# A change to a kernel

A Trainium2 kernel in raw Bass for eight cores. Each change is traced through the code before it is run; then its result is given, and at the end why.

## The inputs

From the reference program:

~~~python
kernel_name = 'mk_recurrent_d1_jaxref_1024_bf49bd'
def setup_inputs(seed: int = 0):
    np.random.seed(seed)
    _w = jnp.asarray
    def _L0_attn_setup():
        import jax, jax.numpy as jnp
        import numpy as np
        EPS = float(np.finfo(np.float32).eps)
        SEQ_LEN = 2048
        NUM_HEADS = 16
        DIM_EMB = 1024
        DIM_HEAD = DIM_EMB // NUM_HEADS
        DIM_K = DIM_EMB
        BATCH = 2
        def cosine_positional_encoding(seq_len, dim):
            idx = jnp.arange(seq_len, dtype=jnp.float32)
            scale = 1.0 / (10000.0 ** (jnp.arange(0, dim, 2, dtype=jnp.float32) / dim) + EPS)
            ang = idx[:, None] * scale[None, :]
            return jnp.stack([jnp.sin(ang), jnp.cos(ang)], axis=-1).reshape(seq_len, dim)
        key = jax.random.key(seed)
        ks = jax.random.split(key, 5)
        s = DIM_EMB ** (-0.5)
        return {'x': jax.random.normal(ks[0], (BATCH, SEQ_LEN, DIM_EMB), dtype=jnp.float32), 'Wq': jax.random.normal(ks[1], (DIM_EMB, DIM_EMB), dtype=jnp.float32) * s, 'Wk': jax.random.normal(ks[2], (DIM_EMB, DIM_EMB), dtype=jnp.float32) * s, 'Wv': jax.random.normal(ks[3], (DIM_EMB, DIM_EMB), dtype=jnp.float32) * s, 'Wo': jax.random.normal(ks[4], (DIM_EMB, DIM_EMB), dtype=jnp.float32) * s}
    _L0_attn_in = _L0_attn_setup()
    def _L0_ffn_setup():
        import jax, jax.numpy as jnp
        import numpy as np
        DIM = 1024
        HIDDEN = 3072
        SCALE = 1.0 / 127.0
        def _dequant(w_int, dtype):
            return w_int.astype(dtype) * jnp.asarray(SCALE, dtype)
        key = jax.random.key(seed)
        k_x, k_g, k_u, k_d = jax.random.split(key, 4)
        x = jax.random.normal(k_x, (4, 2048, DIM), dtype=jnp.float32)
        w_gate = jax.random.randint(k_g, (HIDDEN, DIM), -127, 128, dtype=jnp.int32)
        w_up = jax.random.randint(k_u, (HIDDEN, DIM), -127, 128, dtype=jnp.int32)
        w_down = jax.random.randint(k_d, (DIM, HIDDEN), -127, 128, dtype=jnp.int32)
        return {'x': x, 'w_gate': w_gate, 'w_up': w_up, 'w_down': w_down}
    _L0_ffn_in = _L0_ffn_setup()
    _d = {
        "L0_attn_x": _L0_attn_in["x"],
        "L0_attn_Wq": _L0_attn_in["Wq"],
        "L0_attn_Wk": _L0_attn_in["Wk"],
        "L0_attn_Wv": _L0_attn_in["Wv"],
        "L0_attn_Wo": _L0_attn_in["Wo"],
        "L0_ffn_w_gate": _L0_ffn_in["w_gate"],
        "L0_ffn_w_up": _L0_ffn_in["w_up"],
        "L0_ffn_w_down": _L0_ffn_in["w_down"],
    }
    _x0 = _d["L0_attn_x"]
    _d["L0_attn_x"] = jax.random.normal(jax.random.fold_in(jax.random.key(seed), 1), (4, 4096, 1024), dtype=_x0.dtype)
    del _x0
    return _d
~~~

## The kernel

This version passes the check below. Parts that the changes do not touch are left out, as marked.

~~~python
import math
import numpy as np
import ml_dtypes
from contextlib import ExitStack
import concourse.bass as bass
import concourse.mybir as mybir
from concourse.bass_utils import run_bass_kernel_spmd
F32 = mybir.dt.float32
BF16 = mybir.dt.bfloat16
I32 = mybir.dt.int32
AF = mybir.ActivationFunctionType
ALU = mybir.AluOpType
AX = mybir.AxisListType
NB, S, E, NP, HID = 4, 4096, 1024, 8, 3072
EC = E // 128
HC = HID // 128
OWN = S // 2
NT = S // 128
OT = OWN // 128
NJ = 4
SM = 1.0 / math.sqrt(E)
SCLAMP = 1280.0
CG = 0.25 / 127.0 ** 3
NCORES = 2 * NB
def core_rows(t):
    tiles = np.arange(NT)
    rows = (tiles[:, None] * 128 + np.arange(128)[None, :])
    return rows[t::2].reshape(-1), rows[1 - t::2].reshape(-1)
def pos_table():
    EPS = float(np.finfo(np.float32).eps)
# ... lines 31 to 36 left out
    pos = pos_table()
    def columns(w, n):
        return w.reshape(EC, 128, E // n, n).transpose(2, 1, 0, 3)
    def hidden(w):
        return w.reshape(HC, 128, EC, 128).transpose(0, 3, 2, 1)
# ... lines 42 to 44 left out
        wqk=np.ascontiguousarray(np.stack([columns(Wk, 128), columns(Wq, 128)], axis=2)
                                 ).reshape(NP, 128, 2 * E),
        wv=np.ascontiguousarray(columns(Wv, 256)).reshape(NP // 2, 128, 2 * E),
        wo=np.ascontiguousarray(Wo),
# ... lines 49 to 77 left out
STEP = [(p, j, i, pieces) for p in range(NP) for j in range(NJ)
        for i, pieces in enumerate(block_steps(j))]
LEN = [len(block_steps(j)) for j in range(NJ)]
PAIR = sum(LEN)
NSTEP = len(STEP)
NBATCH = NSTEP // 2
PB = PAIR // 2
def is_first(k):
    return STEP[k][2] == 0
def is_last(k):
    return STEP[k][2] == LEN[STEP[k][1]] - 1
def block_of(k):
    return NJ * STEP[k][0] + STEP[k][1]
def masks_of(k):
    return [x for x in STEP[k][3] if x[4] is not None]
MASKED_BY = np.cumsum([len(masks_of(k)) for k in range(NSTEP)]).tolist()
def pair_pieces(p, v_units):
    kq = [("k", p, g) for g in range(8)] + [("q", p, g) for g in range(NJ)]
    v_units = list(v_units)
    out, owed = [], None
    for i, u in enumerate(kq):
        out += [[(u, 0)], [(u, 1)]]
        if owed:
            out[-1].append((owed, None))
        owed = ("n", p, i // 4) if i % 4 == 3 else None
        if v_units:
            out.append([(v_units.pop(0), None)])
            if owed:
                out[-1].append((owed, None))
                owed = None
    if owed:
        out.append([(owed, None)])
    out.append([(u, None) for u in v_units[:1]] + [(("b", p, 0), None)])
    out += [[(u, None)] for u in v_units[1:]]
    return out
MORE = [3, 5, 11, 20, 22, 30]
LESS = [0, 7, 13, 17, 25, 29, 31, 33]
FIRST = pair_pieces(0, [("v", 0, c) for c in range(NT)])
FILL = [[] for _ in range(NBATCH)]
for _p in range(NP - 1):
    _v = [("v", _p // 2 + 1, c) for c in range(16 * (_p % 2), 16 * (_p % 2) + 16)] if _p < 6 else []
    _pieces = pair_pieces(_p + 1, _v)
    _slots = sorted(list(range(PB)) + MORE) if _v else [b for b in range(PB) if b not in LESS]
    for _b, _piece in zip(_slots, _pieces, strict=True):
        FILL[PB * _p + _b] += _piece
for _q, _at in ((0, 7), (1, 15), (2, 24)):
    for _e in range(EC if _q < 2 else EC - 3):
        FILL[PB * (NP - 1) + _at + _e].append((("o", _q, _e), None))
LATE = [(("o", 2, _e), None) for _e in range(EC - 3, EC)]
END = [(("o", 3, _e), None) for _e in range(EC)]
UNIT = {}
for _piece in FIRST + FILL + [LATE, END]:
    for _u, _half in _piece:
        if _half in (None, 1):
            UNIT[_u] = len(UNIT)
def kq_ready(p):
    return 1 + max(UNIT[("k", p, 7)], UNIT[("q", p, NJ - 1)])
def v_ready(p):
    return 1 + UNIT[("v", p // 2, NT - 1)]
GU = ([(0, 0), (1, 0)] + [(0, 1), (1, 1), (2, 0), (2, 1)]
      + [(0, 2), (1, 2), (2, 2), (3, 0), (3, 1), (3, 2)] + [(h, 3) for h in range(4)]
      + [(h, q) for h in range(4, HC) for q in range(4)])
GU_AT = {hq: u for u, hq in enumerate(GU)}
LN_OWN = {0: 1, 2: 2, 6: 3}
LN_AT = {g: 18 + 16 * (g - 4) for g in range(4, 8)}
def stats_after(u):
    return [4 * g + u - a for g, a in LN_AT.items() if 0 <= u - a < 4]
def norm_after(u):
    return [4 * g + u - a - 5 for g, a in LN_AT.items() if 0 <= u - a - 5 < 4]
def turn_after(u):
    return [4 * g + u - a - 6 for g, a in LN_AT.items() if 0 <= u - a - 6 < 4]
def build_program():
    nc = bass.Bass("TRN2", target_bir_lowering=False)
    d = {}
    for name, shape, dt in (
# ... lines 153 to 157 left out
        d[name] = nc.dram_tensor(name, shape, dt, kind="ExternalInput").ap()
    d["out_t"] = nc.dram_tensor("out_t", [E, OWN], F32, kind="ExternalOutput").ap()
    gsp = nc.dram_tensor("g_spill", [E, OWN], F32, kind="Internal").ap()
# ... lines 161 to 163 left out
    BASE = 16512
    XN, H = 0, 65536
    TA, WR, XR, NB_, SMALL = 163840, 172032, 188416, 204800, 208896
    def at(name, offset, shape, dt=BF16):
        return nc.alloc_sbuf_tensor_at(name, [128] + shape, dt, offset=BASE + offset)
    def halves(t, n):
        return t[:].rearrange("p (a b) -> p a b", a=n)
# ... lines 171 to 180 left out
    ao = halves(at("ao", H, [NP * OWN]), NP)
    kk = [at(f"kk{i}", H + 32768 + 8192 * i, [S]) for i in range(2)]
    qq = [at(f"qq{i}", H + 49152 + 4096 * i, [OWN]) for i in range(2)]
    ex = [at(f"ex{i}", H + 57344 + 2048 * i, [1024]) for i in range(4)]
    vv = [halves(at(f"vv{i}", a, [NT * 192]), NT)
          for i, a in enumerate((H + 65536, H + 77824, WR, H + 94208))]
    wv = [at(f"wv{i}", a, [2 * E]) for i, a in enumerate((WR + 12288, H + 90112))]
    pos = at("pos", XR, [S])
    avs = [at(f"avs{i}", XR + 8192 + 2048 * i, [512], F32) for i in range(2)]
    rs = at("rs", XR + 12288, [512], F32)
    sq = [at(f"sq{i}", a, [512]) for i, a in enumerate(
        (XR + 14336, XR + 15360, SMALL + 1376, SMALL + 2400))]
    wqk = at("wqk_s", NB_, [2 * E])
    wo = halves(at("wo_s", XN, [EC * E]), EC)
# ... lines 195 to 210 left out
    def x_tile(n):
        return xo[n] if n < OT else xr[n % 4]
    def xb_tile(n):
        return xb_own[n % 8] if n < OT else xb_oth[n % 2]
    def xn_group(g):
        return xn[g // 4][:, :, (g % 4) * 512:(g % 4 + 1) * 512]
    def xn_tile(n):
        return xn[n // OT][:, :, (n % OT) * 128:(n % OT + 1) * 128]
    with ExitStack() as top:
        e = top.enter_context
        def sem(name):
            return e(nc.semaphore(name))
        def sems(name, n):
            return [sem(f"{name}{i}") for i in range(n)]
        sc = [e(nc.psum_tensor(f"sc{i}", [128, 1024], F32)) for i in range(2)]
        av = [e(nc.psum_tensor(f"av{i}", [128, 512], F32)) for i in range(2)]
        pf = [e(nc.psum_tensor(f"pf{i}", [128, 512], F32)) for i in range(2)]
# ... lines 228 to 239 left out
        down_done, tanh2_done, g_done = sem("down_done"), sem("tanh2_done"), sem("g_done")
        g_spilled = sems("g_spilled", 2)
        pos_landed, wqk_landed, wv_landed = sem("pos_landed"), sem("wqk_landed"), sems("wv_landed", 2)
        ones_set, wo_landed = sem("ones_set"), sem("wo_landed")
        fill_full, fill_read, sq_done = sem("fill_full"), sem("fill_read"), sem("sq_done")
        spread_done, kall_done, bias_min = sem("spread_done"), sem("kall_done"), sem("bias_min")
        bias_ready = sem("bias_ready")
        sc_done, exp_done, masked, av_done = (sem("sc_done"), sem("exp_done"), sem("masked"),
                                              sem("av_done"))
        av_read, ln_done, rs_done, ao_done = (sem("av_read"), sem("ln_done"), sem("rs_done"),
                                              sem("ao_done"))
        g_landed, xt_landed = sems("g_landed", 8), sems("xt_landed", 8)
        gated, out_ready, out_stored = sem("gated"), sem("out_ready"), sems("out_stored", 8)
        def down_of(v):
            return gate[v % 3]
        def out_unit(i):
            q, ec = i // EC, i % EC
            return slice(ec * 128, (ec + 1) * 128), slice(q * 512, (q + 1) * 512)
        with nc.Block("all") as block:
            @block.sync
            def _(sync):
                sync.dma_start(out=ident[:], in_=d["ident"]).then_inc(ident_landed, 16)
                for n in range(NT):
                    if n >= OT + 4:
                        sync.wait_ge(xn_done, n - 3)
                    landed = x_landed[n] if n < OT else xr_landed[n % 4]
                    sync.dma_start(out=x_tile(n)[:], in_=x_rows[n]).then_inc(landed, 16)
                for v in range(4 * EC):
                    rows, cols = slice(v // 4 * 128, v // 4 * 128 + 128), slice(v % 4 * 512, v % 4 * 512 + 512)
                    sync.wait_ge(g_done, v + 1)
                    sync.dma_start(out=gsp[rows, cols], in_=ag[v % 2][:]).then_inc(g_spilled[v % 2], 16)
                def load(i):
                    rows, cols = out_unit(i)
                    sync.dma_start(out=gs[i % 8][:], in_=gsp[rows, cols]).then_inc(g_landed[i % 8], 16)
                    sync.dma_start(out=xs[i % 8][:], in_=d["x_t"][rows, cols]).then_inc(xt_landed[i % 8], 16)
                for par in range(2):
                    sync.wait_ge(g_spilled[par], 16 * 2 * EC)
                sync.wait_ge(fill_full, kq_ready(NP - 1))
                for i in range(8):
                    load(i)
                for i in range(4 * EC):
                    rows, cols = out_unit(i)
                    sync.wait_ge(out_ready, i + 1)
                    sync.dma_start(out=d["out_t"][rows, cols], in_=os_[i % 8][:]
                                   ).then_inc(out_stored[i % 8], 16)
                    if i + 8 < 4 * EC:
                        load(i + 8)
                for i in range(8):
                    sync.wait_ge(out_stored[i], 16 * EC // 2)
            @block.gpsimd
            def _(gpsimd):
                def hidden_done(hc):
                    gpsimd.wait_ge(up_done, 1 + max(GU_AT[hc, q] for q in range(4)))
                def scale_of(g, tile=None):
                    cols = slice(0, 4) if tile is None else slice(tile, tile + 1)
                    gpsimd.wait_ge(var_done, g + 4 if tile is None else tile + 1)
                    gpsimd.tensor_tensor(rstd[g % 2][:, cols], var[g % 2][:, cols], powers[:, cols], ALU.pow
                                         ).then_inc(rstd_done, 1)
                gpsimd.dma_start(out=wgu[0][:], in_=d["wgu"][0]).then_inc(wgu_landed[0], 16)
                gpsimd.memset(powers[:], -0.5).then_inc(powers_set, 1)
                gpsimd.wait_ge(powers_set, 1)
                for n in range(4):
                    scale_of(0, n)
                for hc in range(1, HC):
                    if hc >= 4:
                        hidden_done(hc - 4)
                    else:
                        gpsimd.wait_ge(x_landed[4 * hc - 1], 16)
                    gpsimd.dma_start(out=wgu[hc % 4][:], in_=d["wgu"][hc]).then_inc(wgu_landed[hc % 4], 16)
                    if hc < 4:
                        scale_of(hc)
                    if hc in (8, 12, 16, 20):
                        scale_of(hc // 4 + 2)
                    if hc == 21:
                        gpsimd.wait_ge(xn_done, NT)
                        gpsimd.dma_start(out=pos[:], in_=d["pos"]).then_inc(pos_landed, 16)
                        gpsimd.wait_ge(turn_done, NT)
                        gpsimd.dma_start(out=wqk[:], in_=d["wqk"][0]).then_inc(wqk_landed, 16)
                for ec in range(EC):
                    if ec < 2:
                        hidden_done(HC - 3 + ec)
                    else:
                        gpsimd.wait_ge(down_done, 4 * (ec - 1))
                    gpsimd.dma_start(out=wd[ec % 2][:], in_=d["wd"][ec]).then_inc(wd_landed[ec % 2], 16)
                    if ec == 1:
                        hidden_done(HC - 1)
                        gpsimd.dma_start(out=wv[0][:], in_=d["wv"][0]).then_inc(wv_landed[0], 16)
                gpsimd.wait_ge(down_done, 4 * EC)
                gpsimd.dma_start(out=wv[1][:], in_=d["wv"][1]).then_inc(wv_landed[1], 16)
                for i in range(4):
                    if i == 3:
                        for par in range(2):
                            gpsimd.wait_ge(g_spilled[par], 16 * 2 * EC)
                    gpsimd.memset(vv[i][:, :, 64:128], 1.0).then_inc(ones_set, 1)
                for p in range(1, NP):
                    gpsimd.wait_ge(fill_full, kq_ready(p - 1))
                    gpsimd.dma_start(out=wqk[:], in_=d["wqk"][p]).then_inc(wqk_landed, 16)
                    if p in (1, 3):
                        duo = (p + 3) // 2
                        gpsimd.wait_ge(fill_full, 1 + UNIT["v", duo - 2, NT - 1])
                        gpsimd.dma_start(out=wv[duo % 2][:], in_=d["wv"][duo]).then_inc(wv_landed[duo % 2], 16)
                gpsimd.wait_ge(fill_full, kq_ready(NP - 1))
                gpsimd.dma_start(out=wo, in_=wo_rows).then_inc(wo_landed, 16)
            @block.tensor
            def _(tensor):
# ... lines 345 to 376 left out
                for v in range(4 * EC):
# ... lines 378 to 384 left out
                    for hc in range(HC):
                        mm = tensor.matmul(down_of(v), wd[ec % 2][:, hc * 128:(hc + 1) * 128],
                                           h[:, hc, q * 512:(q + 1) * 512],
                                           start=(hc == 0), stop=(hc == HC - 1))
                    mm.then_inc(down_done, 1)
                def fill(unit, half):
                    n = UNIT[unit]
                    dst = pf[n % 2]
                    if half in (None, 0) and n >= 2:
                        tensor.wait_ge(fill_read, n - 1)
                    if unit[0] in ("k", "q"):
                        _, p, g = unit
                        if half == 0:
                            if n == 0:
                                tensor.wait_ge(turn_read, NT)
                            tensor.wait_ge(wqk_landed, 16 * (p + 1))
                        first = 0 if unit[0] == "k" else E
                        for ec in range(4 * half, 4 * half + 4):
                            mm = tensor.matmul(dst[:], wqk[:, first + ec * 128:first + (ec + 1) * 128],
                                               xn_group(g)[:, ec, :], start=(ec == 0), stop=(ec == EC - 1))
                        if half == 1:
                            mm.then_inc(fill_full, 1)
                    elif unit[0] == "v":
                        _, duo, c = unit
                        tensor.wait_ge(wv_landed[duo % 2], 16 * (duo // 2 + 1))
                        for ec in range(EC):
                            mm = tensor.matmul(dst[:, 0:256], xn_tile(c)[:, ec, :],
                                               wv[duo % 2][:, ec * 256:(ec + 1) * 256],
                                               start=(ec == 0), stop=(ec == EC - 1))
                        mm.then_inc(fill_full, 1)
                    elif unit[0] == "n":
                        _, p, i = unit
                        tensor.wait_ge(consts_landed, 48)
                        tensor.wait_ge(sq_done, 12 * p + 4 * i + 4)
                        for g in range(4):
                            mm = tensor.matmul(dst[32 * g:32 * g + 32, :], ones[:, 0:32], sq[g][:],
                                               start=True, stop=True)
                        mm.then_inc(fill_full, 1)
                    elif unit[0] == "b":
                        tensor.wait_ge(spread_done, unit[1] + 1)
                        tensor.matmul(dst[:, 0:12], ones[:], spread[:], start=True, stop=True
                                      ).then_inc(fill_full, 1)
                    else:
                        _, q, ec = unit
                        tensor.wait_ge(wo_landed, 16)
                        tensor.wait_ge(ao_done, NJ * (NP - 1) + q + 1)
                        for rc in range(NP):
                            mm = tensor.matmul(dst[:], wo[:, rc, ec * 128:(ec + 1) * 128],
                                               ao[:, rc, q * 512:(q + 1) * 512],
                                               start=(rc == 0), stop=(rc == NP - 1))
                        mm.then_inc(fill_full, 1)
                def scores(k):
                    p, j, i, pieces = STEP[k]
                    if i == 0 and j == 0:
                        tensor.wait_ge(fill_read, kq_ready(p))
                    if k >= 2:
                        tensor.wait_ge(exp_done, k - 1)
                    for slot, q0, w, c0, _ in pieces:
                        for hd in range(2):
                            mm = tensor.matmul(sc[k % 2][:, hd * 512 + c0:hd * 512 + c0 + w],
                                               kk[p % 2][hd * 64:(hd + 1) * 64, slot * 128:(slot + 1) * 128],
                                               qq[p % 2][hd * 64:(hd + 1) * 64,
                                                         j * 512 + q0:j * 512 + q0 + w],
                                               start=True, stop=True)
                    mm.then_inc(sc_done, 1)
                def values(k):
                    p, j, i, pieces = STEP[k]
                    if is_first(k):
                        if j == 0:
                            tensor.wait_ge(fill_read, v_ready(p))
                            tensor.wait_ge(ones_set, min(4, 2 * (p // 2) + 2))
                        if block_of(k) >= 1:
                            tensor.wait_ge(av_read, 2 * block_of(k))
                    tensor.wait_ge(exp_done, k + 1)
                    if masks_of(k):
                        tensor.wait_ge(masked, MASKED_BY[k])
                    for piece in pieces:
                        slot, q0, w, c0, _ = piece
                        for hd in range(2):
                            mm = tensor.matmul(av[hd][:, q0:q0 + w],
                                               vv[p % 4][:, slot, hd * 64:hd * 64 + 128],
                                               ex[k % 4][:, hd * 512 + c0:hd * 512 + c0 + w],
                                               start=is_first(k), stop=is_last(k) and piece is pieces[-1])
                    mm.then_inc(av_done, 1)
                for piece in FIRST:
                    for unit, half in piece:
                        fill(unit, half)
                for b in range(NBATCH):
                    scores(2 * b)
                    scores(2 * b + 1)
                    early = b >= 1 and is_last(2 * b - 2)
                    if early:
                        values(2 * b - 2)
                    for unit, half in FILL[b]:
                        fill(unit, half)
                    if b >= 1:
                        if not early:
                            values(2 * b - 2)
                        values(2 * b - 1)
                values(NSTEP - 2)
                values(NSTEP - 1)
                for unit, half in LATE + END:
                    fill(unit, half)
            @block.scalar
            def _(scalar):
                def turned_out(n):
                    scalar.wait_ge(turn_done, n + 1)
                    scalar.copy(xn_tile(n), turned[n % 2].rearrange("p (ec t) -> p ec t", ec=EC)
                                ).then_inc(turn_read, 1)
                scalar.wait_ge(x_landed[3], 16)
                scalar.dma_start(out=ones[:], in_=d["ones"]).then_inc(consts_landed, 16)
                scalar.dma_start(out=masks[:], in_=d["masks"]).then_inc(consts_landed, 16)
# ... lines 497 to 511 left out
                for v in range(4 * EC):
                    scalar.wait_ge(down_done, v + 1)
                    if v < 2:
                        scalar.wait_ge(silu_done, len(GU))
                    else:
                        scalar.wait_ge(g_done, v - 1)
                    scalar.activation(tg[v % 2][:], down_of(v), AF.Tanh, scale=CG).then_inc(tanh2_done, 1)
                def log_sum(blk, hd):
                    if hd == 0:
                        scalar.wait_ge(av_read, 2 * (blk + 1))
                        if blk >= 1:
                            scalar.wait_ge(ao_done, blk)
                        scalar.activation(rs[0:64, :], avs[0][64:128, :], AF.Ln).then_inc(ln_done, 1)
                    else:
                        scalar.activation(rs[64:128, :], avs[1][0:64, :], AF.Ln).then_inc(ln_done, 1)
                def reciprocal(blk):
                    scalar.wait_ge(ln_done, 2 * (blk + 1))
                    scalar.activation(rs[:], rs[:], AF.Exp, scale=-1.0).then_inc(rs_done, 1)
                for k in range(NSTEP):
                    p, j, i, _ = STEP[k]
                    if i == 0 and j == 0:
                        scalar.wait_ge(bias_ready, p + 1)
                    scalar.wait_ge(sc_done, k + 1)
                    if k >= 4:
                        scalar.wait_ge(av_done, k - 3)
# ... lines 537 to 551 left out
            def _(vector):
                def stats(n):
# ... lines 554 to 565 left out
                    if n < 4:
                        vector.wait_ge(stats_done, n + 1)
                        vector.tensor_scalar(var[g][:, i:i + 1], mv[g][:, 2 * i + 1:2 * i + 2], 1e-5, None,
                                             ALU.add).then_inc(var_done, 1)
                    elif i == 3:
                        vector.wait_ge(stats_done, n + 1)
                        vector.tensor_scalar(var[g][:], mv[g][:].rearrange("p (i two) -> p i two", two=2)[:, :, 1],
                                             1e-5, None, ALU.add).then_inc(var_done, 1)
                def normalise(n):
                    g, i = n // 4, n % 4
                    vector.wait_ge(rstd_done, n + 1 if g == 0 else g + 4)
                    if 8 <= n < OT:
                        vector.wait_ge(turn_done, n - 7)
# ... lines 579 to 583 left out
                def own_group(g):
                    for n in range(4 * g, 4 * g + 4):
                        stats(n)
                    for n in range(4 * g, 4 * g + 4):
                        normalise(n)
# ... lines 589 to 593 left out
                for u in range(len(GU)):
# ... lines 595 to 598 left out
                    vector.scalar_tensor_tensor(ag[u % 2][:], tg[u % 2][:], 1.0, gate[u % 3],
                                                ALU.add, ALU.mult).then_inc(silu_done, 1)
                    vector.wait_ge(up_done, u + 1)
                    vector.wait_ge(silu_done, u + 1)
                    vector.tensor_tensor(h[:, hc, q * 512:(q + 1) * 512], ag[u % 2][:], up[u % 3],
                                         ALU.mult).then_inc(h_done, 1)
                    for n in stats_after(u):
                        stats(n)
                    for n in norm_after(u):
                        normalise(n)
                for v in range(4 * EC):
                    vector.wait_ge(tanh2_done, v + 1)
                    if v >= 2:
                        vector.wait_ge(g_spilled[v % 2], 16 * (v // 2))
                    else:
                        vector.wait_ge(h_done, len(GU))
                    vector.scalar_tensor_tensor(ag[v % 2][:], tg[v % 2][:], 1.0, down_of(v),
                                                ALU.add, ALU.mult).then_inc(g_done, 1)
                def fill(unit):
                    n = UNIT[unit]
                    src = pf[n % 2]
                    if unit[0] in ("k", "q"):
                        kind, p, g = unit
                        dst = (kk if kind == "k" else qq)[p % 2][:, g * 512:(g + 1) * 512]
                        if n == 0:
                            vector.wait_ge(pos_landed, 16)
                        if p >= 2 and g == 0:
                            vector.wait_ge(sc_done, PAIR * (p - 1))
                        vector.wait_ge(fill_full, n + 1)
                        vector.tensor_tensor(dst, src[:], pos[:, g * 512:(g + 1) * 512], ALU.add
                                             ).then_inc(fill_read, 1)
                        vector.wait_ge(fill_read, n + 1)
                        if g % 4 == 0 and (kind, p, g) != ("k", 0, 0):
                            before = {"q": ("n", p, 1), "k": ("n", p, 0) if g else ("n", p - 1, 2)}[kind]
                            vector.wait_ge(fill_full, UNIT[before] + 1)
                        vector.tensor_tensor(sq[g % 4][:], dst, dst, ALU.mult).then_inc(sq_done, 1)
                    elif unit[0] == "v":
                        _, duo, c = unit
                        if c == 0 and duo >= 2:
                            vector.wait_ge(av_done, PAIR * 2 * (duo - 1))
                        if c == 0 and duo == 1:
                            for par in range(2):
                                vector.wait_ge(g_spilled[par], 16 * 2 * EC)
                        vector.wait_ge(fill_full, n + 1)
                        for i in range(2):
                            op = vector.tensor_copy(
                                vv[(2 * duo + i) % 4][:, c, :].rearrange("p (a b) -> p a b", a=3)[:, 0:3:2, :],
                                src[:, i * 128:(i + 1) * 128].rearrange("p (a b) -> p a b", a=2))
                        op.then_inc(fill_read, 1)
                    elif unit[0] == "n":
                        _, p, i = unit
                        vector.wait_ge(fill_full, n + 1)
                        vector.reduce_max(norm[:, i:i + 1], src[:], axis=AX.X).then_inc(fill_read, 1)
                        if i == 2:
                            vector.wait_ge(fill_read, n + 1)
                            for c in range(3):
                                op = vector.tensor_scalar(spread[:, 4 * c:4 * c + 4], sel[:], norm[:, c:c + 1],
                                                          None, ALU.mult)
                            op.then_inc(spread_done, 1)
                    elif unit[0] == "b":
                        p = unit[1]
                        vector.wait_ge(fill_full, n + 1)
                        vector.reduce_max(kall[:], src[:, 0:8], axis=AX.X).then_inc(kall_done, 1)
                        b = bias[:, NJ * p:NJ * (p + 1)]
                        vector.wait_ge(kall_done, p + 1)
                        vector.tensor_scalar(b, src[:, 8:12], kall[:, 0:1], 0.5, ALU.add, ALU.mult
                                             ).then_inc(fill_read, 1)
                        vector.wait_ge(fill_read, n + 1)
                        vector.tensor_scalar(b, b, SCLAMP, -SM, ALU.min, ALU.mult).then_inc(bias_min, 1)
                        vector.wait_ge(bias_min, p + 1)
                        vector.tensor_scalar(b, b, 12.0, None, ALU.add).then_inc(bias_ready, 1)
                    else:
                        _, q, ec = unit
                        i = EC * q + ec
                        vector.wait_ge(g_landed[i % 8], 16 * (i // 8 + 1))
                        vector.wait_ge(fill_full, n + 1)
                        if i >= 8:
                            vector.wait_ge(out_stored[i % 8], 16 * (i // 8))
                        vector.scalar_tensor_tensor(os_[i % 8][:], src[:], CG, gs[i % 8][:],
                                                    ALU.mult, ALU.mult).then_inc(fill_read, 1)
                        vector.wait_ge(xt_landed[i % 8], 16 * (i // 8 + 1))
                        vector.wait_ge(fill_read, n + 1)
                        vector.tensor_tensor(os_[i % 8][:], os_[i % 8][:], xs[i % 8][:], ALU.add
                                             ).then_inc(out_ready, 1)
                def mask(k):
                    for _, _, _, c0, m in masks_of(k):
                        part = ex[k % 4][:].rearrange("p (hd c) -> p hd c", hd=2)[:, :, c0:c0 + 128]
                        vector.wait_ge(exp_done, k + 1)
                        vector.tensor_tensor(part, part,
                                             masks[:, m * 128:(m + 1) * 128].unsqueeze(1).broadcast_to([128, 2, 128]),
                                             ALU.mult).then_inc(masked, 1)
                def block_out(blk, k):
                    vector.wait_ge(av_done, k + 1)
                    if blk >= 1:
                        vector.wait_ge(ao_done, blk)
                    for hd in range(2):
                        vector.tensor_copy(avs[hd][:], av[hd][:]).then_inc(av_read, 1)
                def block_scaled(blk):
                    p, j = blk // NJ, blk % NJ
                    vector.wait_ge(rs_done, blk + 1)
                    vector.wait_ge(av_read, 2 * (blk + 1))
                    for hd in range(2):
                        part = slice(hd * 64, (hd + 1) * 64)
                        op = vector.tensor_tensor(ao[part, p, j * 512:(j + 1) * 512], avs[hd][part, :],
                                                  rs[part, :], ALU.mult)
                    op.then_inc(ao_done, 1)
                vector.wait_ge(consts_landed, 48)
                for piece in FIRST:
                    for unit, half in piece:
                        if half != 0:
                            fill(unit)
                scaled = 0
                for b in range(NBATCH):
                    steps = [k for k in (2 * b - 2, 2 * b - 1) if k >= 0]
                    for k in steps:
                        mask(k)
                    for k in (2 * b - 8, 2 * b - 7):
                        if k >= 0 and is_last(k) and scaled <= block_of(k):
                            block_scaled(block_of(k))
                            scaled = block_of(k) + 1
                    for k in steps[:1]:
                        if is_last(k):
                            if scaled < block_of(k):
                                block_scaled(scaled)
                                scaled += 1
                            block_out(block_of(k), k)
                    for unit, half in FILL[b]:
                        if half != 0:
                            fill(unit)
                    for k in steps[1:]:
                        if is_last(k):
                            if scaled < block_of(k):
                                block_scaled(scaled)
                                scaled += 1
                            block_out(block_of(k), k)
                for k in (NSTEP - 2, NSTEP - 1):
                    mask(k)
                while scaled < NP * NJ - 1:
                    block_scaled(scaled)
                    scaled += 1
                block_out(NP * NJ - 1, NSTEP - 1)
                block_scaled(NP * NJ - 1)
                for unit, half in LATE + END:
                    fill(unit)
    return nc
def kernel(L0_attn_x, L0_attn_Wq, L0_attn_Wk, L0_attn_Wv, L0_attn_Wo,
           L0_ffn_w_gate, L0_ffn_w_up, L0_ffn_w_down):
    x = np.asarray(L0_attn_x, dtype=np.float32)
    maps, owns = host_inputs(
        x,
        np.asarray(L0_attn_Wq, np.float32), np.asarray(L0_attn_Wk, np.float32),
        np.asarray(L0_attn_Wv, np.float32), np.asarray(L0_attn_Wo, np.float32),
        np.asarray(L0_ffn_w_gate, np.int32), np.asarray(L0_ffn_w_up, np.int32),
        np.asarray(L0_ffn_w_down, np.int32))
    nc = build_program()
    res = run_bass_kernel_spmd(nc, maps, core_ids=list(range(NCORES)))
    out = np.empty((NB, S, E), np.float32)
    for c, (b, own) in enumerate(owns):
        out[b][own] = np.asarray(res.results[c]["out_t"], np.float32).T
    return out
~~~

## The check

Each version is built for the chip and then run in the instruction-level simulator with its race detector on. The run must end, and the outputs must be finite and agree with the reference within bounds. A version can fail by a data race, a semaphore race, a deadlock, NaN or inf, wrong values, a read of memory that it has not written, or a refusal by the build. The simulator fills memory that was never written with NaN and refuses most reads of bytes that still belong to an earlier tile. The race detector takes semaphore waits and drains, with what follows from them, as order. Queue order serves between TensorE's matmuls and transposes, except in the row-tile case below; on another engine it does not order a compute instruction's write after an earlier compute instruction's read, whatever the distance. It also counts as data races, when nothing orders them, two engines on one PSUM bank and 32-partition quadrant, reads included; two matmuls from different row tiles of one tiling mode into one bank and quadrant; and two Pool instructions in which different Q7 cores both read or both write the same 16 partitions, the cores being counted from each operand's start partition. A wait on an engine's compute instruction covers its earlier compute instructions. Most reads of SBUF or PSUM bytes last written under another tensor's name are refused, padding included.

## Change 1, to the kernel above

~~~diff
--- before.py
+++ after.py
@@ -110,25 +110,50 @@
     out.append([(u, None) for u in v_units[:1]] + [(("b", p, 0), None)])
     out += [[(u, None)] for u in v_units[1:]]
     return out
-MORE = [3, 5, 11, 20, 22, 30]
-LESS = [0, 7, 13, 17, 25, 29, 31, 33]
+def row_pieces(p, v_units):
+    out = []
+    v_sets = [(("v",) + v_units[0][1:2] + (v_units[i][2],), v_units[i + 1]) for i in range(0, len(v_units), 2)]
+    kq_sets = [(("k", p, g), ("k", p, g + 1)) for g in range(0, 8, 2)] + \
+              [(("q", p, g), ("q", p, g + 1)) for g in range(0, NJ, 2)]
+    for i, s in enumerate(kq_sets):
+        out += [[(s, ph)] for ph in range(4)]
+        if v_sets:
+            v = v_sets.pop(0)
+            out += [[(v, 0)], [(v, 1)]]
+        elif i % 2:
+            out.append([])
+        if i % 2:
+            out[-1].append((("n", p, i // 2), None))
+    rest = [[(v, ph)] for v in v_sets for ph in range(2)] or [[]]
+    rest[min(1, len(rest) - 1)].append((("b", p, 0), None))
+    return out + rest
+MORE = [1, 3, 10, 15, 20, 27]
+LESS = [7, 12, 22, 25, 31, 33]
 FIRST = pair_pieces(0, [("v", 0, c) for c in range(NT)])
 FILL = [[] for _ in range(NBATCH)]
 for _p in range(NP - 1):
     _v = [("v", _p // 2 + 1, c) for c in range(16 * (_p % 2), 16 * (_p % 2) + 16)] if _p < 6 else []
-    _pieces = pair_pieces(_p + 1, _v)
+    _pieces = row_pieces(_p + 1, _v)
     _slots = sorted(list(range(PB)) + MORE) if _v else [b for b in range(PB) if b not in LESS]
     for _b, _piece in zip(_slots, _pieces, strict=True):
         FILL[PB * _p + _b] += _piece
-for _q, _at in ((0, 7), (1, 15), (2, 24)):
-    for _e in range(EC if _q < 2 else EC - 3):
-        FILL[PB * (NP - 1) + _at + _e].append((("o", _q, _e), None))
-LATE = [(("o", 2, _e), None) for _e in range(EC - 3, EC)]
+for _q, _at, _n in ((0, 7, 4), (1, 15, 4), (2, 25, 2)):
+    for _i in range(2 * _n):
+        FILL[PB * (NP - 1) + _at + _i].append(((("o", _q, _i // 2 * 2), ("o", _q, _i // 2 * 2 + 1)), _i % 2))
+LATE = [(("o", 2, _e), None) for _e in range(4, EC)]
 END = [(("o", 3, _e), None) for _e in range(EC)]
+def phases(s):
+    return 4 if s[0][0] in ("k", "q") else 2
+def is_set(unit):
+    return isinstance(unit[0], tuple)
 UNIT = {}
 for _piece in FIRST + FILL + [LATE, END]:
     for _u, _half in _piece:
-        if _half in (None, 1):
+        if is_set(_u):
+            if _half == phases(_u) - 1:
+                UNIT[_u[0]] = len(UNIT)
+                UNIT[_u[1]] = len(UNIT)
+        elif _half in (None, 1):
             UNIT[_u] = len(UNIT)
 def kq_ready(p):
     return 1 + max(UNIT[("k", p, 7)], UNIT[("q", p, NJ - 1)])
@@ -433,6 +458,41 @@
                                                ao[:, rc, q * 512:(q + 1) * 512],
                                                start=(rc == 0), stop=(rc == NP - 1))
                         mm.then_inc(fill_full, 1)
+                def fill_set(pair, ph):
+                    ua, ub = pair
+                    n = UNIT[ua]
+                    swapped, part = divmod(ph, phases(pair) // 2)
+                    chunks = range(4 * part, 4 * part + 4) if phases(pair) == 4 else range(EC)
+                    if ph == 0:
+                        tensor.wait_ge(fill_read, n)
+                        if ua[0] in ("k", "q"):
+                            tensor.wait_ge(wqk_landed, 16 * (ua[1] + 1))
+                        elif ua[0] == "v":
+                            tensor.wait_ge(wv_landed[ua[1] % 2], 16 * (ua[1] // 2 + 1))
+                        else:
+                            tensor.wait_ge(wo_landed, 16)
+                            tensor.wait_ge(ao_done, NJ * (NP - 1) + ua[1] + 1)
+                    def half_of(unit, bank, c, rows):
+                        first, last = c == 0 and not swapped, c == EC - 1 and bool(swapped)
+                        if unit[0] in ("k", "q"):
+                            _, _, g = unit
+                            col = (0 if unit[0] == "k" else E) + c * 128
+                            return tensor.matmul(bank[:], wqk[rows, col:col + 128], xn_group(g)[rows, c, :],
+                                                 start=first, stop=last)
+                        if unit[0] == "v":
+                            _, duo, t = unit
+                            return tensor.matmul(bank[:, 0:256], xn_tile(t)[rows, c, :],
+                                                 wv[duo % 2][rows, c * 256:(c + 1) * 256], start=first, stop=last)
+                        _, q, ec = unit
+                        return tensor.matmul(bank[:], wo[rows, c, ec * 128:(ec + 1) * 128],
+                                             ao[rows, c, q * 512:(q + 1) * 512], start=first, stop=last)
+                    low, high = slice(0, 64), slice(64, 128)
+                    for c in chunks:
+                        ma = half_of(ua, pf[n % 2], c, high if swapped else low)
+                        mb = half_of(ub, pf[(n + 1) % 2], c, low if swapped else high)
+                    if ph == phases(pair) - 1:
+                        ma.then_inc(fill_full, 1)
+                        mb.then_inc(fill_full, 1)
                 def scores(k):
                     p, j, i, pieces = STEP[k]
                     if i == 0 and j == 0:
@@ -447,44 +507,101 @@
                                                          j * 512 + q0:j * 512 + q0 + w],
                                                start=True, stop=True)
                     mm.then_inc(sc_done, 1)
-                def values(k):
+                def values(k, swapped):
                     p, j, i, pieces = STEP[k]
-                    if is_first(k):
-                        if j == 0:
-                            tensor.wait_ge(fill_read, v_ready(p))
-                            tensor.wait_ge(ones_set, min(4, 2 * (p // 2) + 2))
-                        if block_of(k) >= 1:
-                            tensor.wait_ge(av_read, 2 * block_of(k))
-                    tensor.wait_ge(exp_done, k + 1)
-                    if masks_of(k):
-                        tensor.wait_ge(masked, MASKED_BY[k])
+                    if not swapped:
+                        if is_first(k):
+                            if j == 0:
+                                tensor.wait_ge(fill_read, v_ready(p))
+                                tensor.wait_ge(ones_set, min(4, 2 * (p // 2) + 2))
+                            if block_of(k) >= 1:
+                                tensor.wait_ge(av_read, 2 * block_of(k))
+                        tensor.wait_ge(exp_done, k + 1)
+                        if masks_of(k):
+                            tensor.wait_ge(masked, MASKED_BY[k])
                     for piece in pieces:
                         slot, q0, w, c0, _ = piece
                         for hd in range(2):
+                            low = hd == (1 if swapped else 0)
+                            keys = slice(0, 64) if low else slice(64, 128)
                             mm = tensor.matmul(av[hd][:, q0:q0 + w],
-                                               vv[p % 4][:, slot, hd * 64:hd * 64 + 128],
-                                               ex[k % 4][:, hd * 512 + c0:hd * 512 + c0 + w],
-                                               start=is_first(k), stop=is_last(k) and piece is pieces[-1])
-                    mm.then_inc(av_done, 1)
+                                               vv[p % 4][keys, slot, hd * 64:hd * 64 + 128],
+                                               ex[k % 4][keys, hd * 512 + c0:hd * 512 + c0 + w],
+                                               start=is_first(k) and not swapped,
+                                               stop=swapped and is_last(k) and piece is pieces[-1])
+                    if swapped:
+                        mm.then_inc(av_done, 1)
+                def fills(pieces):
+                    for unit, half in pieces:
+                        if is_set(unit):
+                            fill_set(unit, half)
+                        else:
+                            fill(unit, half)
                 for piece in FIRST:
-                    for unit, half in piece:
-                        fill(unit, half)
+                    fills(piece)
+                owed = []
                 for b in range(NBATCH):
+                    sets = [x for x in FILL[b] if is_set(x[0])]
+                    k0, k1 = 2 * b - 2, 2 * b - 1
                     scores(2 * b)
-                    scores(2 * b + 1)
-                    early = b >= 1 and is_last(2 * b - 2)
-                    if early:
-                        values(2 * b - 2)
-                    for unit, half in FILL[b]:
-                        fill(unit, half)
-                    if b >= 1:
-                        if not early:
-                            values(2 * b - 2)
-                        values(2 * b - 1)
-                values(NSTEP - 2)
-                values(NSTEP - 1)
-                for unit, half in LATE + END:
-                    fill(unit, half)
+                    if b == 0:
+                        scores(1)
+                        fills(FILL[b])
+                        continue
+                    if is_last(k0):
+                        for k in owed:
+                            values(k, True)
+                        if owed:
+                            scores(2 * b + 1)
+                        values(k0, False)
+                        if owed or len(sets) == 2:
+                            fills(sets[:1])
+                        else:
+                            scores(2 * b + 1)
+                        values(k0, True)
+                        if not owed and len(sets) == 2:
+                            scores(2 * b + 1)
+                        fills(sets[1:] if owed or len(sets) == 2 else sets)
+                        values(k1, False)
+                        owed = [k1]
+                    elif is_first(k0):
+                        fills(sets[:-1])
+                        for k in owed:
+                            values(k, True)
+                        scores(2 * b + 1)
+                        fills(sets[-1:])
+                        values(k0, False)
+                        values(k1, False)
+                        owed = [k0, k1]
+                    elif sets or owed:
+                        for k in owed:
+                            values(k, True)
+                        scores(2 * b + 1)
+                        fills(sets[:-1])
+                        values(k0, False)
+                        values(k1, False)
+                        fills(sets[-1:])
+                        owed = [k0, k1]
+                        if sets:
+                            values(k0, True)
+                            values(k1, True)
+                            owed = []
+                    else:
+                        values(k0, False)
+                        values(k1, False)
+                        scores(2 * b + 1)
+                        values(k0, True)
+                        values(k1, True)
+                    fills([x for x in FILL[b] if not is_set(x[0])])
+                for k in owed:
+                    values(k, True)
+                fills(LATE[:1])
+                values(NSTEP - 2, False)
+                values(NSTEP - 1, False)
+                fills(LATE[1:2])
+                values(NSTEP - 2, True)
+                values(NSTEP - 1, True)
+                fills(LATE[2:] + END)
             @block.scalar
             def _(scalar):
                 def turned_out(n):
@@ -614,24 +731,41 @@
                         vector.wait_ge(h_done, len(GU))
                     vector.scalar_tensor_tensor(ag[v % 2][:], tg[v % 2][:], 1.0, down_of(v),
                                                 ALU.add, ALU.mult).then_inc(g_done, 1)
+                def fill_sum(unit):
+                    n = UNIT[unit]
+                    kind, p, g = unit
+                    dst = (kk if kind == "k" else qq)[p % 2][:, g * 512:(g + 1) * 512]
+                    if n == 0:
+                        vector.wait_ge(pos_landed, 16)
+                    if p >= 2 and g == 0:
+                        vector.wait_ge(sc_done, PAIR * (p - 1))
+                    vector.wait_ge(fill_full, n + 1)
+                    vector.tensor_tensor(dst, pf[n % 2][:], pos[:, g * 512:(g + 1) * 512], ALU.add
+                                         ).then_inc(fill_read, 1)
+                def fill_square(unit):
+                    kind, p, g = unit
+                    dst = (kk if kind == "k" else qq)[p % 2][:, g * 512:(g + 1) * 512]
+                    vector.wait_ge(fill_read, UNIT[unit] + 1)
+                    if g % 4 == 0 and (kind, p, g) != ("k", 0, 0):
+                        before = {"q": ("n", p, 1), "k": ("n", p, 0) if g else ("n", p - 1, 2)}[kind]
+                        vector.wait_ge(fill_full, UNIT[before] + 1)
+                    vector.tensor_tensor(sq[g % 4][:], dst, dst, ALU.mult).then_inc(sq_done, 1)
                 def fill(unit):
+                    if is_set(unit):
+                        if unit[0][0] in ("k", "q"):
+                            fill_sum(unit[0])
+                            fill_sum(unit[1])
+                            fill_square(unit[0])
+                            fill_square(unit[1])
+                        else:
+                            fill(unit[0])
+                            fill(unit[1])
+                        return
                     n = UNIT[unit]
                     src = pf[n % 2]
                     if unit[0] in ("k", "q"):
-                        kind, p, g = unit
-                        dst = (kk if kind == "k" else qq)[p % 2][:, g * 512:(g + 1) * 512]
-                        if n == 0:
-                            vector.wait_ge(pos_landed, 16)
-                        if p >= 2 and g == 0:
-                            vector.wait_ge(sc_done, PAIR * (p - 1))
-                        vector.wait_ge(fill_full, n + 1)
-                        vector.tensor_tensor(dst, src[:], pos[:, g * 512:(g + 1) * 512], ALU.add
-                                             ).then_inc(fill_read, 1)
-                        vector.wait_ge(fill_read, n + 1)
-                        if g % 4 == 0 and (kind, p, g) != ("k", 0, 0):
-                            before = {"q": ("n", p, 1), "k": ("n", p, 0) if g else ("n", p - 1, 2)}[kind]
-                            vector.wait_ge(fill_full, UNIT[before] + 1)
-                        vector.tensor_tensor(sq[g % 4][:], dst, dst, ALU.mult).then_inc(sq_done, 1)
+                        fill_sum(unit)
+                        fill_square(unit)
                     elif unit[0] == "v":
                         _, duo, c = unit
                         if c == 0 and duo >= 2:
@@ -680,6 +814,10 @@
                         vector.wait_ge(fill_read, n + 1)
                         vector.tensor_tensor(os_[i % 8][:], os_[i % 8][:], xs[i % 8][:], ALU.add
                                              ).then_inc(out_ready, 1)
+                def fills(pieces):
+                    for unit, half in pieces:
+                        if half is None or half == (phases(unit) - 1 if is_set(unit) else 1):
+                            fill(unit)
                 def mask(k):
                     for _, _, _, c0, m in masks_of(k):
                         part = ex[k % 4][:].rearrange("p (hd c) -> p hd c", hd=2)[:, :, c0:c0 + 128]
@@ -704,9 +842,7 @@
                     op.then_inc(ao_done, 1)
                 vector.wait_ge(consts_landed, 48)
                 for piece in FIRST:
-                    for unit, half in piece:
-                        if half != 0:
-                            fill(unit)
+                    fills(piece)
                 scaled = 0
                 for b in range(NBATCH):
                     steps = [k for k in (2 * b - 2, 2 * b - 1) if k >= 0]
@@ -722,9 +858,7 @@
                                 block_scaled(scaled)
                                 scaled += 1
                             block_out(block_of(k), k)
-                    for unit, half in FILL[b]:
-                        if half != 0:
-                            fill(unit)
+                    fills(FILL[b])
                     for k in steps[1:]:
                         if is_last(k):
                             if scaled < block_of(k):
@@ -738,8 +872,7 @@
                     scaled += 1
                 block_out(NP * NJ - 1, NSTEP - 1)
                 block_scaled(NP * NJ - 1)
-                for unit, half in LATE + END:
-                    fill(unit)
+                fills(LATE + END)
     return nc
 def kernel(L0_attn_x, L0_attn_Wq, L0_attn_Wk, L0_attn_Wv, L0_attn_Wo,
            L0_ffn_w_gate, L0_ffn_w_up, L0_ffn_w_down):
~~~

### Trace

1. Hunks in order.
- `row_pieces`, new `MORE`, `LESS`: replace `pair_pieces` for pairs 1 to 7; change `FILL`.
- Loop `for _q, _at, _n`, `LATE`: output units become sets in pair 7; `LATE` grows to 4 units.
- `phases`, `is_set`, `UNIT`: two consecutive numbers per set.
- `fill_set`: TensorE writes both `pf` banks from 64-row halves; waits `fill_read`, increments `fill_full` twice.
- `values(k, swapped)`: splits keys in halves, writes `av[0]`, `av[1]`; `av_done` only on the swapped half.
- TensorE batch loop: new order of scores, values, sets, `owed`.
- Vector: `fill_sum`, `fill_square`, set dispatch, `fills`.

2. Do the piece counts fit `strict=True`? With 16 V units: 8 V sets, 6 K/Q sets. Each K/Q set gives 4 pieces plus 2 for a V set, so 36; the two remaining V sets give 4. Total 40 = PB + 6, so PB = 34. The old split gives 36 + 1 + 3 = 40, the same PB. Without V: 24 + 3 empty pieces + 1 = 28 = 34 − 6 (six entries in `LESS`). This fits.

3. Numbering. `v_sets` builds `("v", duo, c)`, the same tuple as its unit. Both members of a set are numbered at the last phase, so n and n+1 use different `pf` banks. `fill_set` at `ph == 0` waits `fill_read` n, meaning every earlier unit has been read. With V sets, "n" units sit at pieces 11, 23, 35 and "b" at 37, each behind a finished set. Could a batch with two pieces put a later `ph 0` ahead of an owed "n" unit, since TensorE issues sets first? The doubled slots hold pieces (1,2), (4,5), (12,13), (18,19), (24,25), (32,33). None contains 11, 23, 35 or 37, so that deadlock does not arise.

4. Vector side. For a K/Q set: `fill_sum` a, `fill_sum` b, then squares. `fill_read` goes n+1, n+2; each square waits for its own value. `sq_done` still totals 12 per pair. The square of k4 waits for "n" 0, in batch 9, while set k4/k5 is complete at piece 15, batch 12. No cycle there. `kk`, `qq` reuse keeps `vector.wait_ge(sc_done, PAIR * (p - 1))`.

5. Deadlock through `owed`. `scores(2b)` waits `exp_done` 2b−1, step 2b−2; that exp waits `av_done` 2b−5, so it needs step 2b−6, two or more batches earlier. A last step left as k1 is finished in the next batch by `values(k, True)` before the next `values(k0, False)`. Vector's `block_out` for it sits after that batch's fills. No cycle shows in the printed lines.

6. Operands. `wqk[rows, ...]` with `xn_group(g)[rows, c, :]`, and `vv[keys]` with `ex[keys]`, start both operands at partition 0 or 64, so row tiles (0) and (64) of 64 rows. Outputs cover 128 partitions and up to 512 fp32, one bank. This is legal. Start flags: `pf` gets `start` at c 0 of the unswapped half; `values` starts on the unswapped half of the first step. Since the swapped half adds to the same columns, the sums cover all 128 contraction rows once, when executed in issue order.

7. What orders the halves on one bank? In `fill_set`, bank `pf[n % 2]` gets the low row tile in phases 0, 1 and the high row tile in phases 2, 3. In `values`, `av[0]` gets low rows with `swapped` False and high rows with True. These are two row tiles of one 64-row mode, same bank, all four quadrants. The Trainium skill's PSUM page says different row tiles may not access a bank at the same time and that software must synchronize them. Under the check, queue order does not count across such row tiles, so a semaphore path or an explicit drain is needed.

8. First trip. Slots begin 0, 1, 1, 2, so `FILL[0]` holds phase 0 of set (k,1,0)/(k,1,1), and `FILL[1]` holds phases 1 and 2. At b = 1, k0 = 0 takes the `is_first` branch:
- `scores(2)`, waits `exp_done` 1;
- `fills(sets[:-1])`: phase 1, low rows into `pf[n % 2]`, c = 4 to 7;
- `scores(3)`, waits `exp_done` 2;
- `fills(sets[-1:])`: phase 2, high rows into `pf[n % 2]`, c = 0.
Does `exp_done` 2 cover phase 1? It comes from exp of step 1, which waited for `sc_done` 2, set by `scores(1)`. `scores(1)` was issued in batch 0 before `fills(FILL[0])`, so it precedes both phase 0 and phase 1. Phase 2 has no wait of its own, since the waits stand under `if ph == 0`. No semaphore connects the phase 1 writes with the phase 2 writes.

9. Does an instruction between them help? `scores(3)` uses 64-row operands for both heads, `kk[...][hd * 64:(hd + 1) * 64]`, into the `sc` banks. It is no 128-row matmul and no drain. The TensorE page says matmuls start and end in program order, so on silicon the halves may well come out right. By the check's rule that order is not accepted here.

10. The same in `values`. At b = 1, `values(0, False)`, `values(1, False)` write `av[0]` from low rows. If step 2 is not last, batch 2 issues `scores(4)` (waits `exp_done` 3, covering `scores(2)`, before those values) and then `values(0, True)`, high rows into `av[0]`. The swapped branch has no wait. A middle trip with sets and nothing owed runs `values(k1, False)`, a set, `values(k0, True)`; a set past phase 0 has no wait, and phase 0's `fill_read` reaches only older fills. With neither sets nor owed, `scores(2b + 1)` waits for `exp_done` 2b, which reaches `scores(2b - 1)` of the batch before, so it does not cover `values(k0, False)`.

11. Where order does exist: from `values(k0, True)` of a last step to `values(k1, False)` of the next block, `tensor.wait_ge(av_read, 2 * block_of(k))` closes it, as `av_read` follows `av_done`. Between sets `fill_read` closes it. At the tail, `fills(LATE[1:2])` puts 128-row matmuls between the halves of the last two steps. None of these reaches step 8. `block_steps` is left out, so LEN is not known, but step 8 needs only that step 0 is first and not last; were step 0 last, the `is_last` branch would issue phase 1, `values(0, True)`, `scores(3)`, phase 2, again without a wait covering phase 1.

12. Weighing: counts, numbering, operands and waits for progress close. The unordered pair in step 8 occurs on every schedule at b = 1, and `values` repeats it. The sums would probably be right in issue order, so wrong values are less likely to be what is reported. The forecast is a data race on a PSUM bank between row tiles; the remaining doubt is whether the detector accepts the intervening matmuls of both row tiles as separation.

Verdict before the run: it fails with a data race (chance of passing: 24 in 100).

### Result

The version failed with a data race.

~~~text
PsumBankConflict: PSUM bank conflict (core 0): PE WRITE(pf0) and the earlier PE WRITE(pf0) both use PSUM bank 6, partitions 0-31, and nothing orders them: the earlier instruction is PE instruction #2948 and engine PE is only synchronized with PE instructions through #2929. PSUM collision: two Tensor Engine matmuls from different row tiles (stationary operands at SBUF partitions 0 and 64, tiling mode 64x128) write the same PSUM bank quadrant (partitions 0-127 and 0-127) without ordering. The PE array runs different row tiles of one tiling mode concurrently; on trn2 this is NRT error 1004 (PSUM_COLLISION) at 4 or more fp32 columns per matmul and silently wrong sums at 1-2 columns.
Prior Instruction I-4023 :  PE Matmult out=[dt.float32@pf0_set:[[512, 128], [1, 512]]] in=[dt.bfloat16@xn0_43_set+14336:[[16384, 64], [1, 512]], dt.bfloat16@wqk_s_109_set+896:[[2048, 64], [1, 128]]] start_tensor_calc=False stop_tensor_calc=False tile_size=(64, 128) tile_position=(0, 0) 
Current Instruction I-4030 :  PE Matmult out=[dt.float32@pf0_set:[[512, 128], [1, 512]]] in=[dt.bfloat16@xn0_43_set+1048576:[[16384, 64], [1, 512]], dt.bfloat16@wqk_s_109_set+131072:[[2048, 64], [1, 128]]] start_tensor_calc=False stop_tensor_calc=False tile_size=(64, 128) tile_position=(64, 0) 
~~~

## Trying a fix

Step 8 found it: I-4023 is phase 1's c = 7, offset 896, and I-4030 phase 2's c = 0, both on pf0; order reaches only #2929, short of #2948. Step 10's `values` repeats it, also when False follows True, so each switch of row tiles needs a completion wait.

~~~diff
--- before.py
+++ after.py
@@ -276,4 +276,5 @@
         g_landed, xt_landed = sems("g_landed", 8), sems("xt_landed", 8)
         gated, out_ready, out_stored = sem("gated"), sem("out_ready"), sems("out_stored", 8)
+        fill_half, av_half = sem("fill_half"), sem("av_half")
         def down_of(v):
             return gate[v % 3]
@@ -459,4 +460,5 @@
                                                start=(rc == 0), stop=(rc == NP - 1))
                         mm.then_inc(fill_full, 1)
+                issued = {"set": 0, "straight": 0, "swapped": 0}
                 def fill_set(pair, ph):
                     ua, ub = pair
@@ -487,8 +489,13 @@
                         return tensor.matmul(bank[:], wo[rows, c, ec * 128:(ec + 1) * 128],
                                              ao[rows, c, q * 512:(q + 1) * 512], start=first, stop=last)
+                    if ph == phases(pair) // 2:
+                        tensor.wait_ge(fill_half, issued["set"])
                     low, high = slice(0, 64), slice(64, 128)
                     for c in chunks:
                         ma = half_of(ua, pf[n % 2], c, high if swapped else low)
                         mb = half_of(ub, pf[(n + 1) % 2], c, low if swapped else high)
+                    if ph == phases(pair) // 2 - 1:
+                        mb.then_inc(fill_half, 1)
+                        issued["set"] += 1
                     if ph == phases(pair) - 1:
                         ma.then_inc(fill_full, 1)
@@ -510,4 +517,8 @@
                 def values(k, swapped):
                     p, j, i, pieces = STEP[k]
+                    if swapped:
+                        tensor.wait_ge(av_half, issued["straight"])
+                    elif issued["swapped"]:
+                        tensor.wait_ge(av_done, issued["swapped"])
                     if not swapped:
                         if is_first(k):
@@ -532,4 +543,8 @@
                     if swapped:
                         mm.then_inc(av_done, 1)
+                        issued["swapped"] += 1
+                    else:
+                        mm.then_inc(av_half, 1)
+                        issued["straight"] += 1
                 def fills(pieces):
                     for unit, half in pieces:
~~~

Each wait names the newest matmul of the other row tile: `fill_half` before a set's swapped phases, `av_half` before a swapped `values`, `av_done` before a straight one. `fill_read` already orders sets. Every awaited increment is attached to an earlier TensorE instruction, so the waits add no cycle, and each matmul keeps one increment. Two more semaphores should fit. What remains is a fault in the new schedule that this race hid, in the left-out scalar lines or the start flags. Chance of passing: 85 in 100.

The patched version passed the check.

The check passes, so the printed patch holds there; it was not run on a chip. It cures the fault and keeps the split, giving up overlap of the two row tiles across a switch. "Each wait names the newest matmul of the other row tile" is not exact: for bank `pf[n % 2]` that matmul is `ma`, while `mb.then_inc(fill_half, 1)` is on `pf[(n + 1) % 2]`, and its completion covers the earlier `ma`. "Each switch of row tiles needs a completion wait" is too strict: a switch needs order only where both row tiles write the same bank and quadrant, so `ma` and `mb` of one chunk need none between them. At a block's start `av_read` already gave order, so the `av_done` wait adds none there. The hunks were not tested apart.

## Why change 1 failed

The deciding rule is in the Trainium skill's PSUM page and in the message: different row tiles of one mode may not write a bank and quadrant without ordering.

The original fills used all 128 rows, and `scores` put its two row tiles in separate 512-column regions.

The page measures error 1004 or wrong sums when such writes meet. Whether these do, with `scores(3)` between, was not run.

The trace in hindsight. The forecast was right, and step 8 decided it. Step 5 counts wrongly: an owed swapped half comes one batch earlier, not two or more (`scores(6)` in batch 3 needs `values(0, True)`, issued in batch 2), and Vector's `block_out` for a k1 sits after the fills of k1's own batch, not of the next; neither makes a cycle. Step 7's phases hold for K and Q sets only, since V and output sets have one phase per half. Step 11 counts the 128-row matmuls at the tail as order, which nothing printed shows that the checker accepts. Recounted: 40 and 28 pieces for PB = 34, the doubled slots, and the `exp_done` counts. The result settles the doubt of steps 9 and 12: the matmuls issued between are not accepted as order. The remark in step 9 that silicon "may well come out right" is a guess, since starts and ends in program order do not exclude overlap. Step 11's open case rested on the unseen `block_steps`, as it says. The second place, `values` in step 10, was not reported by the run; the patched version guards it with `av_half` and `av_done`.

To carry over. When a matmul is split into row halves that accumulate into one PSUM bank, look for order by a semaphore on completion, or by a drain, between the last matmul of one row tile on that bank and the first of the other. Trace what each nearby wait reaches back to, because the 64-row matmuls issued in between here did not count as order for the checker.
